# A change to a kernel

A Trainium2 kernel in raw Bass. Each change is traced through the code before it is run; then its result is given, and at the end why.

## The inputs

From the reference program:

~~~python
kernel_name = 'mk_decoder_postln_d1_seqx_r8_f45a67'
~~~

The reference program's inputs, by name, type and shape:

~~~text
x: float32 [64, 64, 128]
ctx_1024: float32 [64, 64, 128]
L0_attn_w_qc: float32 [128, 32]
L0_attn_w_qup: float32 [32, 512]
L0_attn_w_k: float32 [128, 64]
L0_attn_w_v: float32 [128, 64]
L0_attn_g_qnorm: float32 [64]
L0_attn_g_knorm: float32 [64]
L0_attn_w_gate: float32 [64, 3]
L0_attn_b_gate: float32 [3]
L0_attn_sink_logit: float32 [8]
L0_attn_w_out_group: float32 [2, 256, 64]
L0_attn_w_out: float32 [128, 128]
L0_xattn_Wq: float32 [128, 128]
L0_xattn_bq: float32 [128]
L0_xattn_Wk: float32 [128, 128]
L0_xattn_bk: float32 [128]
L0_xattn_Wv: float32 [128, 128]
L0_xattn_bv: float32 [128]
L0_xattn_Wo: float32 [128, 128]
L0_xattn_bo: float32 [128]
L0_ffn_norm_scale: float32 [128]
L0_ffn_gate_w: float32 [128, 8]
L0_ffn_gate_b: float32 [8]
L0_ffn_mlp1_w: float32 [8, 128, 512]
L0_ffn_mlp1_b: float32 [8, 512]
L0_ffn_mlp2_w: float32 [8, 256, 128]
L0_ffn_mlp2_b: float32 [8, 128]
~~~

## The kernel

This version passes the check below. Parts that the changes do not touch are left out, as marked.

~~~python
import math
import numpy as np
import concourse.bass as bass
from concourse import mybir
from concourse.alu_op_type import AluOpType as ALU
from contextlib import ExitStack
F32 = mybir.dt.float32
BF16 = mybir.dt.bfloat16
F32R = mybir.dt.float32r
U32 = mybir.dt.uint32
I32 = mybir.dt.int32
HIGH = 0xFFFFF000
ACT = mybir.ActivationFunctionType
AX = mybir.AxisListType
P = 128
T = 64
NEG = -1.0e30
CAP = 4096
TRASH = 2 * CAP
# ... lines 20 to 26 stand in the diff
LISTS = (0, 8 * P * SPLIT + P)
DISP = 8 * CAP + 2 * P
SIGMA7 = 1.0 / (1.0 + math.exp(-1.702 * 7.0))
class Count:
    def __init__(self, eng, sem):
        self.eng, self.sem, self.n, self.shift = eng, sem, 0, None
    def add(self, ins):
        self.n += 1
        ins.then_inc(self.sem, 1)
        return self.n
    def upto(self, n):
        self.eng.wait_ge(self.sem, n if self.shift is None else self.shift + n)
    def settle(self):
        self.upto(self.n)
class Tile:
    def __init__(self, at, lag):
        i, u, unroll, tiles = at
        self.i, self.c, self.unroll = i, u - lag, unroll
        self.static = isinstance(i, int)
        self.t = i * unroll + self.c
        self.live = not self.static or 0 <= self.t < tiles
        self.u2, self.u4 = self.c % 2, self.c % 4
    def wait(self, eng, sem, per=1):
        eng.wait_ge(sem, (self.t + 1) * per)
    def free(self, eng, sem, ahead, per=1):
        if not self.static or self.t >= ahead:
            eng.wait_ge(sem, (self.t + 1 - ahead) * per)
    def ring(self, sems, back=0):
        return sems[(self.c - back) % len(sems)]
    def wait_ring(self, eng, sems, per, back=0):
        if not self.static or self.t >= back:
            n = len(sems)
            eng.wait_ge(self.ring(sems, back), (self.i * (self.unroll // n) + (self.c - back) // n + 1) * per)
def both(eng, own, cross, offset, tiles):
    at = lambda s: (s // 4, s % 4, 4, tiles)
# ... lines 62 to 71 left out
    at = lambda s: (s // 4, s % 4, 4, tiles)
# ... lines 73 to 94 left out
def attention(nc, ctx, ps, x, xT, table, table64, table32, v_dram, x1, tiles, later, disp):
    H, D, W = 8, 64, 69
    GW = 4 * W
    def sb(name, shape, dt=F32):
        return ctx.enter_context(nc.sbuf_tensor("a_" + name, shape, dt))
    def sem(name):
        return ctx.enter_context(nc.semaphore("a_" + name))
# ... lines 102 to 106 left out
    tb, KB, kd, qT, VB = columns(later.high, 9 * 32, 4 * W, 4 * D, 8 * P, 8 * P)
# ... lines 108 to 115 left out
    KB = KB.rearrange("p (b q w) -> p b q w", b=2, q=2)
    kd = kd.rearrange("p (b h d) -> p b h d", b=2, h=2)
    qT = qT.rearrange("p (b c n) -> p b c n", b=2, c=4)
    VB = VB.rearrange("p (b q n) -> p b q n", b=4, q=2)
    E = later.weights.rearrange("p (b h d) -> p b h d", b=4, h=H)
    wqkv = tab[:, 0:640]
    gq, gk, gqc, wgate, bg, snk, cos, sin, maskf, idf = columns(
# ... lines 123 to 148 left out
    st = sb("st", [P, 6])
    mv = sb("mv", [P, 2, 2])
    ve = sb("ve", [P, 1])
    rs = sb("rs", [P, 2])
# ... lines 153 to 156 left out
    ps_y = ps[:, 1, 256:256 + P]
# ... lines 158 to 166 left out
    xT_in, v_spread, v_kept = ([sem(f"{k}{i}") for i in range(4)] for k in ("xT_in", "v_spread", "v_kept"))
    sined, scores_kept, gate_args = sem("sined"), sem("scores_kept"), sem("gate_args")
    projected, kqv_copied, squared = sem("projected"), sem("kqv_copied"), sem("squared")
# ... lines 170 to 173 left out
    summed, mT_copied, y_done, y_added = sem("summed"), sem("mT_copied"), sem("y_done"), sem("y_added")
    ln_var, ln_rstd, x1_done = sem("ln_var"), sem("ln_rstd"), sem("x1_done")
# ... lines 176 to 181 left out
    def sync(sp):
# ... lines 183 to 187 left out
        def load(t):
            if t >= 4:
                sp.wait_ge(projected, t - 3)
# ... lines 191 to 193 left out
        def slot(at):
# ... lines 195 to 211 left out
            b = Tile(at, 1)
            if b.live:
                b.wait(sp, kqv_copied)
                sp.dma_start(v_dram[bass.ds(b.t * P, P), :], qk[:, b.u4, 9, :]).then_inc(b.ring(v_kept), 16)
            e = Tile(at, 5)
# ... lines 217 to 226 stand in the diff
                sp.dma_start(xt[:, f.u2, :], x[bass.ds(f.t * P, P), :]).then_inc(f.ring(x_in), 16)
            g = Tile(at, 10)
            if g.live:
                g.wait(sp, x1_done)
                sp.dma_start(x1[bass.ds(g.t * P, P), :], xo[:, g.u2, :]).then_inc(g.ring(stored), 16)
        return slot
    def tensor(pe):
# ... lines 234 to 243 left out
        def slot(at):
# ... lines 245 to 253 left out
            if e.live:
# ... lines 255 to 259 left out
                for j in range(2):
                    nc.tensor.matmul(ps_S[:, j, :], idb[:, :], maskb[:, :], start=True, stop=False,
                                     skip_group_check=True)
# ... lines 263 to 271 left out
            if d.live:
# ... lines 273 to 279 left out
                nc.tensor.transpose(ps_kT, kd[:, d.u2, :, :].rearrange("p h d -> p (h d)"),
                                    idf[:, :]).then_inc(turned, 1)
            if k.live:
# ... lines 283 to 289 left out
                last.then_inc(y_done, 1)
            if a.live:
# ... lines 292 to 296 left out
                nc.tensor.matmul(flat[:, 512:640], xTt[:, a.u4, :], wqkv[:, 512:640],
                                 start=True, stop=True).then_inc(projected, 1)
                if a.t == 0:
                    output_product()
            if h.live:
# ... lines 302 to 308 stand in the diff
                        ps_mT.rearrange("p (c t) -> p c t", c=4)[:, :, D * q:D * q + D],
                        VB[:, h.u4, q, :], PT[:, :, D * q:D * q + D], start=True, stop=True)
                last.then_inc(summed, 1)
        return slot
    def scalar(act):
        act.wait_ge(prods, 1)
        nc.scalar.activation(wqkv[:, 0:512], ps_qT, ACT.Copy).then_inc(weights_kept, 1)
        def slot(at):
            a, d, e, h = (Tile(at, n) for n in (0, 3, 4, 7))
            if h.live:
                h.wait(act, P_turned)
                h.free(act, summed, 1)
                nc.scalar.activation(PT[:, :, :].rearrange("p c t -> p (c t)"), ps_PT,
                                     ACT.Copy).then_inc(PT_copied, 1)
            if d.live:
                d.wait(act, turned)
                d.free(act, scored, 2)
                nc.scalar.activation(qT[:, d.u2, :, :].rearrange("p c t -> p (c t)"), ps_qT,
                                     ACT.Copy).then_inc(qT_copied, 1)
# ... lines 328 to 336 left out
            if a.live:
                a.wait(act, projected)
                a.free(act, turned, 4)
                a.wait_ring(act, v_kept, 16, back=4)
                nc.scalar.activation(qk[:, a.u4, :, :], ps_qkv, ACT.Copy).then_inc(kqv_copied, 1)
                a.free(act, mean_sq, 2)
                nc.scalar.activation(sq[:, a.u2, :, 0:D], ps_qk, ACT.Square,
                                     scale=D ** -0.5).then_inc(squared, 1)
                if a.t == 0:
                    act.wait_ge(prods, 2)
                    nc.scalar.activation(wc[:, :, :].rearrange("p c n -> p (c n)"), ps_mT,
                                         ACT.Copy).then_inc(weights_kept, 1)
# ... lines 349 to 358 left out
    def gpsimd(pool):
        n = Count(pool, pool_n)
        G = nc.gpsimd
# ... lines 362 to 422 left out
    def vector(dve):
        n = Count(dve, dve_n)
        V = nc.vector
# ... lines 426 to 439 left out
        def slot(at):
# ... lines 441 to 508 left out
            if c.live:
# ... lines 510 to 512 left out
                V.scalar_tensor_tensor(kd[:, c.u2, :, :], qk[:, c.u4, 8:9, :].to_broadcast([P, 2, D]),
                                       rinv[:, c.u4, 8:9], gg[:, :, :], ALU.mult,
                                       ALU.mult).then_inc(k_normed, 1)
# ... lines 516 to 526 left out
            if f.live:
# ... lines 528 to 545 left out
                V.scalar_tensor_tensor(pc[:, f.u2, :, :], ex[:, f.u2, :, 0:2], 1.0 / 32,
                                       wt[:, :, 0:1].to_broadcast([P, H, 2]),
                                       ALU.mult, ALU.mult).then_inc(mixing, 1)
        return slot
    return sync, tensor, scalar, gpsimd, vector, stored
class Later:
# ... lines 552 to 558 stand in the diff
            return ctx.enter_context(nc.sbuf_tensor("l_" + name, shape, dt))
# ... lines 560 to 568 stand in the diff
        self.VB = sb("VB", [P, 4, 2, 8, 32])
        keys, weights = sb("keys", [P, 3072]), sb("weights", [P, 2048])
        shifted = sb("shifted", [P, 16 * P])
        self.keys, self.weights, self.shifted = keys[:, :], weights[:, :], shifted[:, :]
        self.R = sb("R", [P, 32, 2, ROW])
# ... lines 574 to 577 left out
        self.rs = sb("rs", [P, 32, 2])
# ... lines 579 to 586 left out
        self.onesb = sb("onesb", [P, P], BF16)
# ... lines 588 to 590 left out
        self.W1_high, self.W1_low = sem("W1_high"), sem("W1_low")
        self.all_filled = 16 * (self.FILLS + 1)
# ... lines 593 to 599 stand in the diff
        self.loads += [(self.W1[:, e:e + 2, :], ap["w1"][:, e:e + 2, :]) for e in range(0, E, 2)]
        self.all_loaded = 16 * len(self.loads)
# ... lines 602 to 616 stand in the diff
    def sb(name, shape, dt=F32):
        return ctx.enter_context(nc.sbuf_tensor("x_" + name, shape, dt))
    def sem(name):
        return ctx.enter_context(nc.semaphore("x_" + name))
    wq, wk, wv, wo, idf, hm = later.wq, later.wk, later.wv, later.wo, later.idf, later.hm
    bqc, bkc, bvc, VB, Braw = later.bqc, later.bkc, later.bvc, later.VB, later.Braw
    bo_raw, bo = later.bo_raw, later.bo
    bo_part, bo_rest = sb("bo_part", [72, 2, P], BF16), sb("bo_rest", [72, 2, P])
# ... lines 625 to 634 stand in the diff
    l2 = sb("l2", [P, 8, 8])
    m1, m2, r1, r2 = (sb(k, [P, 8]) for k in ("m1", "m2", "r1", "r2"))
# ... lines 637 to 653 left out
    er = sb("er", [P, 2])
    eri = sb("eri", [P, 2, 2], I32)
# ... lines 656 to 662 stand in the diff
    mx = sb("mx", [P, H])
    sh = later.shifted[:, 0:2 * H * T].rearrange("p (b h k) -> p b h k", b=2, h=H)
    E = later.weights.rearrange("p (b h k) -> p b h k", b=2, h=H)
    PT = sb("PT", [P, 8, P])
# ... lines 667 to 684 stand in the diff
    B_in = sem("B_in")
# ... lines 686 to 693 stand in the diff
    x_turned, x1T_ready, projected, q_ready, k_ready, v_projected, v_ready = (
        sem(n) for n in ("x_turned", "x1T_ready", "projected", "q_ready", "k_ready", "v_projected", "v_ready"))
    scored, shifted, exped = sem("scored"), sem("shifted"), sem("exped")
    P_turned, PT_ready, summed, normed = sem("P_turned"), sem("PT_ready"), sem("summed"), sem("normed")
    o_turned, oT_ready, y_done, y_added = (sem(n) for n in ("o_turned", "oT_ready", "y_done", "y_added"))
    ln_var, ln_rstd = sem("ln_var"), sem("ln_rstd")
    dve_n = sem("dve_n")
    scattered = later.scattered
    def step_of(at):
        return at[0] * U + at[1]
# ... lines 704 to 709 left out
    def send_row(pool, row):
# ... lines 711 to 713 left out
        if row == 0:
            pool.wait_ge(later.pattern_made, 3)
        pool.wait_ge(placed, B + 1)
        nc.gpsimd.indirect_dma_start(
            out=disp[:, :], out_offset=bass.IndirectOffsetOnAxis(ap=pos[:, B, k_, j:j + 1], axis=0),
# ... lines 719 to 729 stand in the diff
        def slot(at):
            a, h = (Tile(at, n) for n in (0, 9))
            if a.live:
                a.wait_ring(sp, x1_stored, 16)
                a.free(sp, x_turned, 4)
                sp.dma_start(xa[:, a.u4, :], x1[a.t * P:a.t * P + P, :]).then_inc(xa_in[a.u4], 16)
                a.free(sp, v_projected, 8)
                sp.dma_start(ct[:, a.t % 8, :], ctxT[:, a.t * P:a.t * P + P]).then_inc(ct_in[a.u4], 16)
            if a.static and a.t == 6:
                for r_ in (0, 32, 64):
# ... lines 740 to 761 stand in the diff
                f.wait(pe, exped)
                f.free(pe, PT_ready, 1)
                for c in range(8):
                    last = nc.tensor.transpose(ps_PT[:, c, :],
                                               E[:, f.u2, 2 * c:2 * c + 2, :].rearrange("p h k -> p (h k)"),
# ... lines 767 to 788 left out
            if a.live:
                nc.tensor.transpose(ps_x, xa[:, a.u4, :], idf[:, :]).then_inc(x_turned, 1)
            if h.live:
                nc.tensor.transpose(ps_oT, o_[:, h.u2, :], idf[:, :]).then_inc(o_turned, 1)
            if b.live:
                b.wait(pe, x1T_ready)
# ... lines 795 to 803 left out
                last.then_inc(v_projected, 1)
            if b.live:
# ... lines 806 to 824 stand in the diff
                B = last_of[z.t]
                size = BATCHES[B][1]
                if step_of(at) > WEAVE + 1:
                    pe.wait_ge(later.y_ready, step_of(at) - WEAVE - 1)
                pe.wait_ge(chosen, B + 1)
                pe.wait_ge(counted, B + 1)
                nc.tensor.matmul(ps_rank[:, 0:size, :], upper[:, :], ohs[:, B % 2, 0:size, :], start=True, stop=False,
                                 skip_group_check=True)
                last = nc.tensor.matmul(ps_rank[:, 0:size, :], later.onesb[:, :],
                                        cum[:, B + part_of(B), :].unsqueeze(1).to_broadcast([P, size, 8]), start=False,
                                        stop=False, skip_group_check=True)
                for i in range(size - 1):
                    last = nc.tensor.matmul(ps_rank[:, i + 1:size, :], later.onesb[:, :],
# ... lines 838 to 853 stand in the diff
                for c in range(8):
                    for q in range(2):
                        last = nc.tensor.matmul(ps_O[T * q:T * q + T, c, :], PT[:, c, T * q:T * q + T],
                                                VB[:, f.u4, q, c, :], start=True, stop=True)
                last.then_inc(summed, 1)
        def tally(part):
            B = (firsts, len(BATCHES))[part]
            pe.wait_ge(rank_read, B)
            pe.wait_ge(counted, B + 1)
            nc.tensor.matmul(ps_cnt, later.onesb[:, :], cum[:, B + part, :], start=True, stop=True).then_inc(tallied, 1)
# ... lines 864 to 870 stand in the diff
                act.wait_ge(gap, B + 1)
                nc.scalar.activation(e2[:, 0:size], df[:, 0:size], ACT.Exp).then_inc(gap_exp, 1)
            if e.live:
                e.wait(act, shifted)
                e.free(act, P_turned, 2)
                nc.scalar.activation(E[:, e.u2, :, :], sh[:, e.u2, :, :], ACT.Exp,
                                     scale=D ** -0.5).then_inc(exped, 1)
            if f.live:
                f.wait(act, P_turned)
                f.free(act, summed, 1)
                nc.scalar.activation(PT[:, :, :], ps_PT, ACT.Copy).then_inc(PT_ready, 1)
            if a.live:
# ... lines 883 to 890 stand in the diff
                nc.scalar.activation(oT[:, h.u2, :], ps_oT, ACT.Identity, bias=bvc[:, :]).then_inc(oT_ready, 1)
            if b.live:
                b.wait(act, projected)
                b.free(act, scored, 6)
                b.free(act, k_spread, 4)
                nc.scalar.activation(kT[:, b.u4, :], ps_k, ACT.Identity, bias=bkc[:, :]).then_inc(k_ready, 1)
                nc.scalar.activation(qT[:, b.t % 6, :], ps_q, ACT.Identity, bias=bqc[:, :]).then_inc(q_ready, 1)
            if v.live:
                v.wait(act, v_projected)
                v.free(act, summed, 4)
                for g in range(2):
                    s = slice(T * g, T * g + T)
                    last = nc.scalar.activation(
                        VB[s, v.u4, :, :, D * g:D * g + D],
# ... lines 905 to 914 stand in the diff
                                     scale=later.ns[:, :]).then_inc(W1_scaled, 1)
            if 2 <= w.t < 10:
                e_ = w.t - 2
                act.wait_ge(W1_cut, e_ + 1)
                nc.scalar.activation(later.W1h[:, e_, :], W1c[:, e_ % 2, :], ACT.Copy).then_inc(later.W1_high, 1)
            if w.t == 15:
                act.wait_ge(B_rest, 1)
                nc.scalar.activation(Bpart[:, 0, :], Braw[:, :], ACT.Copy).then_inc(B_part, 1)
                nc.scalar.activation(later.Bs[0:8, :], Braw[0:8, :], ACT.Copy).then_inc(later.B_made, 1)
            if w.t == 17:
                act.wait_ge(B_rest, 2)
                nc.scalar.activation(Bpart[:, 1, :], Brest[:, 0, :], ACT.Copy).then_inc(B_part, 1)
                nc.scalar.activation(later.Bs[32:40, :], Brest[32:40, 0, :], ACT.Copy).then_inc(later.B_made, 1)
            if w.t == 21:
                nc.scalar.activation(later.sel[:, :, :], later.pick[0:72, :].unsqueeze(2).to_broadcast([72, 8, P]),
                                     ACT.Copy).then_inc(later.B_made, 1)
            if w.t == 19:
                act.wait_ge(B_rest, 3)
                nc.scalar.activation(later.Bs[64:72, :], Brest[64:72, 1, :], ACT.Copy).then_inc(later.B_made, 1)
# ... lines 934 to 936 left out
    def gpsimd(pool):
        G = nc.gpsimd
        pool.wait_ge(later.loaded, later.all_loaded)
        pool.wait_ge(later.filled, later.all_filled)
        def slot(at):
            c, k, w = (Tile(at, n) for n in (3, 10, 3))
            if k.live:
# ... lines 944 to 947 left out
                G.tensor_tensor(later.rs[:, k.t, :], ve[:, k.u2, :], later.halfneg[:, 0:2],
                                ALU.pow).then_inc(ln_rstd, 1)
            if c.live:
                c.wait(pool, k_ready)
                c.free(pool, scored, 3)
                G.tensor_tensor(
# ... lines 954 to 956 left out
                    ALU.mult).then_inc(k_spread, 1)
# ... lines 958 to 965 left out
    def vector(dve):
        n = later.count = Count(dve, dve_n)
        mark = [0]
        V = nc.vector
# ... lines 970 to 976 stand in the diff
                    phase, B = i, last_of[z.t - i]
                    size = BATCHES[B][1]
            rank = y.t in last_of
            v_ = lambda ap: ap[:, 0:size]
            bc = lambda ap: ap[:, 0:size].unsqueeze(2).to_broadcast([P, size, 8])
            if phase >= 0:
                rb = later.rt[:, :].unsqueeze(1).to_broadcast([P, size, 8])
                lgB, eqB, eqrB, l2B = lg[:, B % 2, 0:size, :], eq[:, 0:size, :], eqr[:, 0:size, :], l2[:, 0:size, :]
                oh0, oh1, ohsB = oh[:, B % 2, 0, 0:size, :], oh[:, B % 2, 1, 0:size, :], ohs[:, B % 2, 0:size, :]
# ... lines 986 to 999 stand in the diff
                ysize = BATCHES[yB][1]
                dve.wait_ge(ranked, yB + 1)
                V.tensor_tensor(Rk[:, 0:ysize, :], ps_rank[:, 0:ysize, :],
                                later.eoff[part_of(yB)].unsqueeze(1).to_broadcast([P, ysize, 8]),
                                ALU.add).then_inc(rank_read, 1)
            if g.live:
                n.upto(n_rz)
                g.free(dve, o_turned, 2)
                V.tensor_tensor(o_[:, g.u2, :].rearrange("p (h d) -> p h d", d=D).rearrange("p (c h) d -> p c h d", h=2),
                                ps_O[:, :, 0:16].rearrange("p c (h d) -> p c h d", d=D),
                                rz[:, :].rearrange("p (c h) -> p c h", h=2).unsqueeze(3).to_broadcast([P, 8, 2, D]),
                                ALU.mult).then_inc(normed, 1)
            if k.live:
                k.wait(dve, y_done)
                dve.wait_ge(*fourth(xb_in, k.t))
                k.free(dve, row_ready, 2)
                V.tensor_tensor(r[:, k.u2, :], ps_y, xb[:, k.u4, :], ALU.add).then_inc(y_added, 1)
            if d.live:
                d.wait(dve, scored)
# ... lines 1019 to 1025 stand in the diff
            if phase == 1:
                n.upto(mark[0])
# ... lines 1028 to 1034 left out
            if rank:
                dve.wait_ge(rank_read, yB + 1)
# ... lines 1037 to 1073 left out
            if phase == 3:
                n.upto(mark[0])
                mark[0] = n.add(V.tensor_tensor(v_(p2), v_(p1), v_(e2), ALU.mult))
            if k.live:
                n.upto(n_mv)
                V.scalar_tensor_tensor(ve[:, k.u2, :], later.vscale[:, :], mv[:, k.u2, 1:2], later.voff[:, :],
# ... lines 1080 to 1086 stand in the diff
                n.upto(mark[0])
                mark[0] = n.add(V.tensor_reduce(v_(r1), eqrB, AX.X, ALU.max))
            if phase == 1:
                n.upto(mark[0])
# ... lines 1091 to 1095 left out
            if phase == 3:
# ... lines 1097 to 1101 left out
                mark[0] = n.add(V.tensor_copy(R[:, t0:t0 + size, 1, P + 1], v_(p2)))
                c_ = B + part_of(B)
                V.tensor_tensor(cum[:, c_ + 1, :], cum[:, c_, :], cred[:, :], ALU.add).then_inc(counted, 1)
            if w.t == 1:
# ... lines 1106 to 1112 stand in the diff
                    V.tensor_copy(bo[32 * i:32 * i + 1, :], source[32 * i:32 * i + 1, :]).then_inc(bo_made, 1)
                    if i < 2:
# ... lines 1115 to 1130 left out
                dve.wait_ge(B_part, 1)
                V.tensor_tensor(Brest[:, 0, :], Braw[:, :], Bpart[:, 0, :], ALU.subtract).then_inc(B_rest, 1)
# ... lines 1133 to 1141 stand in the diff
            V.tensor_scalar(ni[:, :], ps_cnt, float(P - 1), None, ALU.add).then_inc(tally_read, 1)
        def table(part):
# ... lines 1144 to 1156 left out
            n.settle()
            n.add(V.tensor_reduce(er[:, 1:2], wm[:, :], AX.X, ALU.add))
            V.tensor_scalar(eri[:, part, 0:1], er[:, 0:1], 7.0, None, ALU.min).then_inc(table_made, 1)
            n.settle()
# ... lines 1161 to 1166 stand in the diff
        later.double = double
        return slot, lambda: None
    return sync, tensor, scalar, gpsimd, vector, store_table, late, send_row
def experts(nc, ctx, ps, disp, block_table, Y, out, tiles, later, store_table, late, send_row):
    E, I = 8, 256
    NB, G, Q = 16, 4, 72
# ... lines 1173 to 1177 left out
    def sb(name, shape, dt=F32):
        return ctx.enter_context(nc.sbuf_tensor("m_" + name, shape, dt))
    def sem(name):
        return ctx.enter_context(nc.semaphore("m_" + name))
    W1h, W1l, Bs, sel, W2, idf = later.W1h, later.W1l, later.Bs, later.sel, later.W2, later.idf
# ... lines 1183 to 1195 left out
    st = sb("st", [P, 2, G, 6])
    mv = sb("mv", [P, 2, G, 2])
    ve = sb("ve", [P, 2, G])
    rs = sb("rs", [P, 2, G])
    xo = later.keys[:, 16 * P:24 * P].rearrange("p (b t n) -> p b t n", b=2, t=G)
    nmr = sb("nmr", [P, 2, G])
    ps_t = ps[:, 0:2, 0:2 * P].rearrange("p a (j n) -> p a j n", j=2)
# ... lines 1203 to 1205 left out
    ps_y = ps[:, 7, 0:2 * P].rearrange("p (j n) -> p j n", j=2)
    blk_in, kept = ([sem(f"{k}{i}") for i in range(4)] for k in ("blk_in", "kept"))
    t_turned, t_cut, t_high, t_low, up, gated, multiplied, h_ready, h_turned, hT_ready, down = (
        sem(k) for k in ("t_turned", "t_cut", "t_high", "t_low", "up", "gated", "multiplied", "h_ready",
                         "h_turned", "hT_ready", "down"))
    y_ready = later.y_ready
    rows_in = [sem(f"rows_in{i}") for i in range(groups)]
    stored = [sem(f"stored{i}") for i in range(2)]
    doubled, totalled, ln_var, ln_rstd, shifted, out_done = (
        sem(k) for k in ("doubled", "totalled", "ln_var", "ln_rstd", "shifted", "out_done"))
# ... lines 1216 to 1234 left out
    def sync(sp):
# ... lines 1236 to 1246 left out
        for p in range(PAIRS):
# ... lines 1248 to 1253 left out
            for j in range(2):
                b = 2 * p + j
                sp.dma_start(blk[:, b % NB, :], disp[bass.ds(rows[b], P), :]).then_inc(blk_in[p % 4], 16)
# ... lines 1257 to 1280 left out
    def tensor(pe):
# ... lines 1282 to 1286 left out
        def turn_rows(p):
# ... lines 1288 to 1290 left out
            for j in range(2):
                last = nc.tensor.transpose(ps_t[:, p % 2, j, :], blk[:, (2 * p + j) % NB, 0:P], idf[:, :])
            last.then_inc(t_turned, 1)
# ... lines 1294 to 1300 stand in the diff
            if p < PAIRS:
                pe.wait_ge(t_high, p + 1)
# ... lines 1303 to 1321 left out
            if q >= 0:
                if q >= 1:
                    pe.wait_ge(y_ready, q)
# ... lines 1325 to 1351 left out
        def finish():
            pe.wait_ge(y_ready, PAIRS)
            pe.wait_ge(doubled, tiles)
            for g in range(early, groups):
                nc.tensor.matmul(total(g), idf[:, :], later.XO[:, tiles_of(g), :], start=True, stop=False,
                                 skip_group_check=True)
            for g in range(early, groups):
                pe.wait_ge(rows_in[g], 32)
                nc.tensor.matmul(total(g), idf[:, :], Ya[:, tiles_of(g), :], start=False, stop=False, skip_group_check=True)
                nc.tensor.matmul(total(g), idf[:, :], Yb_late[:, tiles_of(g), :], start=False, stop=True,
                                 skip_group_check=True).then_inc(totalled, 1)
        return begin, pair, finish
    def scalar(act):
# ... lines 1365 to 1383 left out
        def pair(s):
# ... lines 1385 to 1391 left out
            if q >= 0:
# ... lines 1393 to 1399 left out
                last.then_inc(y_ready, 1)
# ... lines 1401 to 1406 left out
            if 0 <= u < PAIRS:
# ... lines 1408 to 1410 left out
                nc.scalar.activation(hT[:, u % 2, :, :], ps_h, ACT.Copy).then_inc(hT_ready, 1)
# ... lines 1412 to 1424 left out
    def gpsimd(pool):
# ... lines 1426 to 1431 left out
        def power(g):
            pool.wait_ge(ln_var, g + 1)
            if g >= 2:
# ... lines 1435 to 1441 stand in the diff
            for row in late:
                if pair_of(row) == q:
                    send_row(pool, row)
            pool.wait_ge(y_ready, q + 1)
# ... lines 1446 to 1458 left out
    def vector(dve):
        n = later.count
        V = nc.vector
        def split(p):
            dve.wait_ge(t_turned, p + 1)
# ... lines 1464 to 1471 left out
            V.tensor_tensor(tl[:, p % 2, :, :], ps_t[:, p % 2, :, :], tTc[:, p % 2, :, :], ALU.subtract).then_inc(t_low, 1)
        def shift(g):
            dve.wait_ge(ln_rstd, g + 1)
            if g >= 2:
                dve.wait_ge(out_done, g - 1)
            V.scalar_tensor_tensor(nmr[:, g % 2, :], mv[:, g % 2, :, 0], -1.0, rs[:, g % 2, :], ALU.mult,
                                   ALU.mult).then_inc(shifted, 1)
        def add(g):
            dve.wait_ge(rows_in[g], 32)
            dve.wait_ge(totalled, g + 1)
            mark[g] = n.add(V.tensor_tensor(Ya[:, tiles_of(g), :], Ya[:, tiles_of(g), :], Yb_early[:, tiles_of(g), :],
                                            ALU.add))
# ... lines 1484 to 1538 left out
def build(nc, ap, out):
    rows = ap["x"].shape[0]
    tiles = rows // P
# ... lines 1542 to 1544 left out
    v_dram, x1 = scratch("v_dram", (rows, T)), scratch("x1_dram", (rows, P))
# ... lines 1546 to 1548 left out
    with ExitStack() as ctx:
        later = Later(nc, ctx, ap)
        ps = ctx.enter_context(nc.psum_tensor("ps", [P, 8, 512], F32))
# ... lines 1552 to 1573 left out
def rope_tables():
# ... lines 1575 to 1578 left out
    return np.tile(np.concatenate([c, c], 1), (2, 1)), np.tile(np.concatenate([-s, s], 1), (2, 1))
def mask_table():
# ... lines 1581 to 1585 left out
    return np.tile(one, (1, 4)).astype(np.float32)
def head_mask_table():
    return (np.arange(P)[:, None] // 8 % 8 == np.arange(8)[None, :]).astype(np.float32)
# ... lines 1589 to 1594 left out
def kernel(**inputs):
# ... lines 1596 to 1599 left out
    a, xa, f = (lambda k, p=p: g["L0_" + p + k] for p in ("attn_", "xattn_", "ffn_"))
# ... lines 1601 to 1603 left out
    ident = np.eye(P, dtype=np.float32)
    arrays = {
        "x": x, "xT": x.T, "ctxT": g["ctx_1024"].reshape(-1, P).T,
        "table": np.concatenate([
            a("w_k"), a("w_v"), rows(a("g_qnorm")), rows(a("g_knorm")), twice(a("g_qnorm")[:, None]), twice(a("w_gate")),
            rows(a("b_gate")), rows(a("sink_logit")), cos, sin, mask_table(), ident], 1),
        "table64": np.concatenate([
# ... lines 1611 to 1617 stand in the diff
            *(at + P * np.arange(P, dtype=np.float32)[:, None] for at in LISTS), np.triu(np.ones((P, P), np.float32), 1),
            rows(np.array([1.0, 1.0 + 1e-5], np.float32)), rows(np.array([1e-5, 1e-10], np.float32)),
            f("mlp2_w").reshape(8, 2, P, P).transpose(2, 0, 1, 3).reshape(P, -1)], 1),
        "bo": xa("bo"), "w1": f("mlp1_w").reshape(8, P, 256, 2).transpose(1, 0, 3, 2).reshape(P, 8, 512),
# ... lines 1622 to 1631 left out
~~~

## The check

Each version is built for the chip and then run in the instruction-level simulator with its race detector on. The run must end, and the outputs must be finite and agree with the reference within bounds. A version can fail by a data race, a semaphore race, a deadlock, NaN or inf, wrong values, a read of memory that it has not written, or a refusal by the build. The simulator fills memory that was never written with NaN and refuses most reads of bytes that still belong to an earlier tile. The race detector takes semaphore waits and drains, with what follows from them, as order. Queue order serves between TensorE's matmuls and transposes, except in the row-tile case below; on another engine it does not order a compute instruction's write after an earlier compute instruction's read, whatever the distance. It also counts as data races, when nothing orders them, two engines on one PSUM bank and 32-partition quadrant, reads included; two matmuls from different row tiles of one tiling mode into one bank and quadrant; and two Pool instructions in which different Q7 cores both read or both write the same 16 partitions, the cores being counted from each operand's start partition. A wait on an engine's compute instruction covers its earlier compute instructions. Most reads of SBUF or PSUM bytes last written under another tensor's name are refused, padding included.

## Change 1, to the kernel above

~~~diff
--- before.py
+++ after.py
@@ -20,7 +20,8 @@
 ROW = P + 2
 SPLIT = 16
 OWN_LAG, CROSS_LAG, OFFSET = 10, 28, 34
-WEAVE = 44
+WEAVE = 42
+GATED = P + 8
 PARTS = ((0, SPLIT), (SPLIT, CAP // P - SPLIT))
 PART_PAIRS = tuple(n + 4 for t, n in PARTS)
 PAIRS = sum(PART_PAIRS)
@@ -217,10 +218,10 @@
             if e.live:
                 e.wait_ring(sp, v_kept, 16)
                 e.free(sp, summed, 4)
-                for q in range(2):
-                    for h in range(2):
-                        sp.dma_start(VB[D * h:D * h + D, e.u4, q, D * h:D * h + D],
-                                     v_dram[bass.ds(e.t * P + D * q, D), :]).then_inc(e.ring(v_spread), 16)
+                for h in range(2):
+                    sp.dma_start(VB[D * h:D * h + D, e.u4, :, D * h:D * h + D],
+                                 v_dram[e.t * P:e.t * P + P, :].rearrange("(q k) d -> k q d", q=2)
+                                 ).then_inc(e.ring(v_spread), 16)
             f = Tile(at, 7)
             if f.live:
                 f.free(sp, y_added, 2)
@@ -302,7 +303,7 @@
                 if h.t == 0:
                     pe.wait_ge(weights_kept, 2)
                 h.wait(pe, PT_copied)
-                h.wait_ring(pe, v_spread, 64)
+                h.wait_ring(pe, v_spread, 32)
                 h.free(pe, mT_copied, 1)
                 for q in range(2):
                     last = nc.tensor.matmul(
@@ -552,7 +553,7 @@
     FILL = 16
     FILLS = 8 * CAP // (P * FILL)
     CHUNK = P * FILL
-    WIDTH = 5 * P + 8 + 4 + 6 * 8 + 3 + P + 4 + 8 * 2 * P
+    WIDTH = 5 * P + 8 + 8 + 1 + 4 + 6 * 8 + 3 + P + 4 + 8 * 2 * P
     def __init__(self, nc, ctx, ap):
         E, I = 8, 256
         def sb(name, shape, dt=F32):
@@ -560,9 +561,9 @@
         def sem(name):
             return ctx.enter_context(nc.semaphore("l_" + name))
         self.table = sb("table", [P, self.WIDTH])
-        (self.idf, self.wq, self.wk, self.wv, self.wo, self.hm, self.bqc, self.bkc, self.bvc, self.ns, self.gw, self.gb,
+        (self.idf, self.wq, self.wk, self.wv, self.wo, self.hm, self.bo_col, self.bqc, self.bkc, self.bvc, self.ns, self.gw, self.gb,
          self.rt, eoff0, eoff1, self.pick, self.bcol, brow0, brow1, self.upper, self.vscale, self.voff, w2) = columns(
-             self.table[:, :], P, P, P, P, P, 8, 1, 1, 1, 1, E, E, E, E, E, E, 1, 1, 1, P, 2, 2, E * 2 * P)
+             self.table[:, :], P, P, P, P, GATED, 8, 1, 1, 1, 1, 1, E, E, E, E, E, E, 1, 1, 1, P, 2, 2, E * 2 * P)
         self.eoff, self.brow = (eoff0, eoff1), (brow0, brow1)
         self.bo_raw, self.bo = sb("bo_raw", [72, P]), sb("bo", [72, P], BF16)
         self.Braw = sb("Braw", [72, 640])
@@ -593,7 +594,7 @@
         self.table_stored = [sem(f"table_stored{i}") for i in range(2)]
         self.scattered = [sem(f"scattered{i}") for i in range(2)]
         self.B_made = sem("B_made")
-        self.y_ready, self.tT_ready = sem("y_ready"), sem("tT_ready")
+        self.y_ready = sem("y_ready")
         part = -(-self.WIDTH // 4)
         self.loads = [(self.bo_raw[r:r + 1, :], ap["bo"].rearrange("(a d) -> a d", a=1)) for r in (0, 32, 64)]
         self.loads += [(self.table[:, c:min(c + part, self.WIDTH)], ap["later_table"][:, c:min(c + part, self.WIDTH)]) for c in range(0, self.WIDTH, part)]
@@ -602,15 +603,16 @@
 def cross_attention(nc, ctx, ps, x1, x1_stored, ctxT, biases, disp, block_table, tiles, later):
     H, D, T = 16, 8, 64
     U, LAG = 4, CROSS_LAG
-    BATCHES = ((0, 8), (8, 8), (16, 4), (20, 4), (24, 4), (28, 4))
+    TALLY = tiles + 2
+    BATCHES = tuple((t, 4) for t in range(0, tiles, 4))
     last_of = {t + n - 1: i for i, (t, n) in enumerate(BATCHES)}
     batch_of = {t + j: i for i, (t, n) in enumerate(BATCHES) for j in range(n)}
     firsts = sum(t < SPLIT for t, n in BATCHES)
     part_of = lambda B: 0 if B < firsts else 1
     scatter_at, sent = {}, 0
     for step in range(tiles + LAG):
-        placed_rows = 2 * sum(n for t, n in BATCHES if step >= t + n + 18)
-        some = min(placed_rows - sent, 2 if step < tiles + 3 else 3) if step < tiles + 10 else 0
+        placed_rows = 2 * sum(n for t, n in BATCHES if step >= t + n + 16)
+        some = min(placed_rows - sent, 2 if step < tiles + 4 else 1) if step < tiles + 10 else 0
         scatter_at[step] = range(sent, sent + some)
         sent += some
     late = range(sent, 2 * tiles)
@@ -625,10 +627,9 @@
     W1c = sb("W1c", [P, 2, 512])
     Brest = sb("Brest", [72, 2, 640])
     Bpart = sb("Bpart", [72, 2, 640], BF16)
-    gw = sb("gw", [P, 8])
+    gates, gw, ones, woT = sb("gates", [P, 8]), sb("gw", [P, 8]), sb("ones", [P, P]), sb("woT", [P, P])
     upper = sb("upper", [P, P], BF16)
     R = later.R
-    tT = sb("tT", [P, 2, P])
     lg = sb("lg", [P, 2, 8, 8])
     eq = sb("eq", [P, 8, 8])
     eqr = sb("eqr", [P, 8, 8])
@@ -656,7 +657,7 @@
     wv2 = wv.rearrange("p (c g d) -> p c g d", g=2, d=D)
     xa = sb("xa", [P, 4, P])
     ct = sb("ct", [P, 8, P])
-    x1T = sb("x1T", [P, 2, P])
+    x1T = sb("x1T", [P, 12, P])
     kT = sb("kT", [P, 4, P])
     qT = sb("qT", [P, 6, P])
     KB = later.keys.rearrange("p (b q c k) -> p b q c k", b=3, q=2, c=8)
@@ -667,18 +668,18 @@
     rz = sb("rz", [P, H])
     o_ = sb("o", [P, 2, P])
     oT = sb("oT", [P, 2, P])
-    xb = sb("xb", [P, 4, P])
-    r = sb("r", [P, 2, P])
+    xb = sb("xb", [P, 4, GATED])
+    r = sb("r", [P, 2, GATED])
     st = sb("st", [P, 6])
     mv = sb("mv", [P, 2, 2])
     ve = sb("ve", [P, 2, 2])
-    ps_x, ps_y, ps_oT = ps[:, 0, 0:P], ps[:, 0, P:2 * P], ps[:, 0, 2 * P:3 * P]
+    ps_x, ps_oT, ps_y = ps[:, 0, 0:P], ps[:, 0, P:2 * P], ps[:, 0, 2 * P:2 * P + GATED]
     ps_q, ps_k = ps[:, 2, 0:P], ps[:, 2, P:2 * P]
     ps_v = ps[:, 2, 2 * P:3 * P].rearrange("p (b f) -> p b f", b=2)
     ps_S = ps[:, 3:5, :].rearrange("p a (h k) -> p (a h) k", k=T)
     ps_PT = ps[:, 5:7, :].rearrange("p a (c t) -> p (a c) t", t=P)
     ps_O = ps[:, 7, 0:256].rearrange("p (c n) -> p c n", n=32)
-    ps_t, ps_lg, ps_cnt = ps[:, 1, 0:P], ps[:, 7, 256:264], ps[:, 7, 336:344]
+    ps_gates, ps_woT, ps_cnt = ps[:, 1, 0:16], ps[:, 1, P:2 * P], ps[:, 7, 336:344]
     ps_rank = ps[:, 7, 272:336].rearrange("p (j e) -> p j e", e=8)
     bo_made, prepared, W1_scaled, W1_cut, B_part, B_rest = (
         sem(k) for k in ("bo_made", "prepared", "W1_scaled", "W1_cut", "B_part", "B_rest"))
@@ -686,8 +687,7 @@
     xa_in, ct_in = ([sem(f"{k}{i}") for i in range(4)] for k in ("xa_in", "ct_in"))
     xb_in = [sem(f"xb_in{i}") for i in range(4)]
     k_spread = sem("k_spread")
-    row_ready, t_turned, logits, lg_kept = (sem(k) for k in ("row_ready", "t_turned", "logits", "lg_kept"))
-    tT_ready = later.tT_ready
+    row_ready, gate_sums, lg_kept = (sem(k) for k in ("row_ready", "gate_sums", "lg_kept"))
     gap, gap_exp, chosen, counted, ranked, rank_read, placed = (
         sem(k) for k in ("gap", "gap_exp", "chosen", "counted", "ranked", "rank_read", "placed"))
     table_made, tallied, tally_read = sem("table_made"), sem("tallied"), sem("tally_read")
@@ -719,11 +719,10 @@
             in_=R[:, t, k_, :], in_offset=None).then_inc(scattered[part_of(B)], 16)
     def bank_read(pe, n):
         if n == 2:
-            pe.wait_ge(lg_kept, tiles)
             pe.wait_ge(rank_read, len(BATCHES) - 1)
+        if n == tiles + 15 - WEAVE:
+            pe.wait_ge(rank_read, len(BATCHES))
         if n == tiles + 17 - WEAVE:
-            pe.wait_ge(rank_read, len(BATCHES))
-        if n == tiles + 19 - WEAVE:
             pe.wait_ge(tally_read, 2)
     later.bank_read = bank_read
     def sync(sp):
@@ -740,22 +739,26 @@
                     sp.dma_start(Braw[r_:r_ + 8, :], biases).then_inc(B_in, 16)
             if h.live:
                 h.free(sp, y_added, 4)
-                sp.dma_start(xb[:, h.u4, :], x1[h.t * P:h.t * P + P, :]).then_inc(h.ring(xb_in), 16)
+                sp.dma_start(xb[:, h.u4, 0:P], x1[h.t * P:h.t * P + P, :]).then_inc(h.ring(xb_in), 16)
         return slot, lambda: store_table(sp, 0)
     def tensor(pe):
         pe.wait_ge(later.loaded, later.all_loaded)
         pe.wait_ge(later.cleared, 9)
         def slot(at):
-            a, b, w, d, f, h, k, m, o, z = (Tile(at, n) for n in (0, 1, 4, 5, 7, 9, 10, 12, 13, 17))
+            a, b, w, d, f, h, k, z = (Tile(at, n) for n in (0, 1, 4, 5, 7, 9, 10, 15))
             if k.live:
                 if k.t == 0:
                     pe.wait_ge(bo_made, 3)
+                    pe.wait_ge(prepared, 3)
                 k.wait(pe, oT_ready)
                 k.free(pe, y_added, 1)
                 before = Tile(at, 1)
                 if before.live:
                     before.wait(pe, x1T_ready)
-                nc.tensor.matmul(ps_y, later.onesb[0:72, :], bo[:, :], start=True, stop=False, skip_group_check=True)
+                nc.tensor.matmul(ps_y[:, 0:P], later.onesb[0:72, :], bo[:, :], start=True, stop=False,
+                                 skip_group_check=True)
+                nc.tensor.matmul(ps_y[:, P:GATED], x1T[:, k.t % 12, :], gw[:, :], start=False, stop=False,
+                                 skip_group_check=True)
                 nc.tensor.matmul(ps_y, oT[:, k.u2, :], wo[:, :], start=False, stop=True,
                                  skip_group_check=True).then_inc(y_done, 1)
             if f.live:
@@ -806,19 +809,21 @@
                 before = Tile(at, 5)
                 if before.live:
                     before.wait(pe, v_ready)
-                nc.tensor.matmul(ps_q, wq[:, :], x1T[:, b.u2, :], start=True, stop=True)
+                nc.tensor.matmul(ps_q, wq[:, :], x1T[:, b.t % 12, :], start=True, stop=True)
                 nc.tensor.matmul(ps_k, wk[:, :], ct[:, b.t % 8, :], start=True, stop=True).then_inc(projected, 1)
-            if m.live:
-                m.wait(pe, row_ready)
-                m.free(pe, tT_ready, 1)
-                nc.tensor.transpose(ps_t, R[:, m.t, 0, 0:P], idf[:, :]).then_inc(t_turned, 1)
+            if step_of(at) == 6:
+                pe.wait_ge(prepared, 1)
+                nc.tensor.transpose(ps_woT, wo[:, 0:P], idf[:, :])
+                nc.tensor.matmul(ps_gates[:, 0:8], ones[:, :], gates[:, :], start=True, stop=True).then_inc(gate_sums, 1)
+            if step_of(at) == 8:
+                pe.wait_ge(prepared, 2)
+                nc.tensor.matmul(ps_gates[:, 0:8], woT[:, :], gw[:, :], start=True, stop=True)
+                nc.tensor.matmul(ps_gates[:, 8:16], ones[:, :], gw[:, :], start=True, stop=True).then_inc(gate_sums, 1)
             before = Tile(at, 8)
             if before.live:
                 before.wait(pe, normed)
-            if step_of(at) == tiles + 6:
+            if step_of(at) == TALLY + 1:
                 pe.wait_ge(tally_read, 1)
-            if o.live:
-                o.free(pe, lg_kept, 1)
             if z.t - 1 in last_of:
                 pe.wait_ge(rank_read, last_of[z.t - 1] + 1)
             if z.t in last_of:
@@ -838,16 +843,11 @@
                                             ohs[:, B % 2, i, :].unsqueeze(1).to_broadcast([P, size - 1 - i, 8]),
                                             start=False, stop=(i == size - 2), skip_group_check=True)
                 last.then_inc(ranked, 1)
-            if step_of(at) == tiles + 5:
+            if step_of(at) == TALLY:
                 tally(0)
-            if step_of(at) == tiles + 18:
+            if step_of(at) == tiles + 16:
                 pe.wait_ge(later.y_ready, step_of(at) - WEAVE - 1)
                 tally(1)
-            if o.live:
-                if o.t == 0:
-                    pe.wait_ge(prepared, 1)
-                o.wait(pe, tT_ready)
-                nc.tensor.matmul(ps_lg, tT[:, o.u2, :], gw[:, :], start=True, stop=True).then_inc(logits, 1)
             if f.live:
                 f.wait(pe, PT_ready)
                 f.wait(pe, v_ready)
@@ -864,7 +864,7 @@
         return slot, lambda: None
     def scalar(act):
         def slot(at):
-            a, b, v, e, f, h, m, w, z = (Tile(at, n) for n in (0, 1, 4, 6, 7, 9, 12, 1, 16))
+            a, b, v, e, f, h, w, z = (Tile(at, n) for n in (0, 1, 4, 6, 7, 9, 1, 14))
             if z.t in last_of:
                 B = last_of[z.t]
                 size = BATCHES[B][1]
@@ -883,8 +883,8 @@
                 a.wait(act, x_turned)
                 if h.live:
                     h.wait(act, o_turned)
-                a.free(act, projected, 2)
-                nc.scalar.activation(x1T[:, a.u2, :], ps_x, ACT.Copy).then_inc(x1T_ready, 1)
+                a.free(act, y_done, 12)
+                nc.scalar.activation(x1T[:, a.t % 12, :], ps_x, ACT.Copy).then_inc(x1T_ready, 1)
             if h.live:
                 h.wait(act, o_turned)
                 h.free(act, y_done, 2)
@@ -905,10 +905,6 @@
                         ps_v[s, :, :].rearrange("p b (c d) -> p b c d", d=D),
                         ACT.Copy)
                 last.then_inc(v_ready, 1)
-            if m.live:
-                m.wait(act, t_turned)
-                m.free(act, logits, 2)
-                nc.scalar.activation(tT[:, m.u2, :], ps_t, ACT.Copy).then_inc(tT_ready, 1)
             if 0 <= w.t < 8:
                 e_ = w.t
                 nc.scalar.activation(later.W1[:, e_, :], later.W1[:, e_, :], ACT.Copy,
@@ -970,7 +966,7 @@
         dve.wait_ge(later.loaded, later.all_loaded)
         dve.wait_ge(later.filled, later.all_filled)
         def slot(at):
-            d, g, k, l, o, w, v, z, y = (Tile(at, m) for m in (5, 8, 10, 11, 14, 1, 2, 14, 18))
+            d, g, k, l, w, v, z, y = (Tile(at, m) for m in (5, 8, 10, 11, 1, 2, 12, 16))
             phase = -1
             for i in range(4):
                 if z.t - i in last_of:
@@ -986,14 +982,9 @@
             if g.live:
                 g.wait(dve, summed)
                 n_rz = n.add(V.reciprocal(rz[:, :].rearrange("p (c h) -> p c h", h=2), ps_O[:, :, 16:18]))
-            if o.live:
-                o.wait(dve, logits)
-                oB = batch_of[o.t]
-                V.tensor_tensor(lg[:, oB % 2, o.t - BATCHES[oB][0], :], ps_lg, later.gb[:, :],
-                                ALU.add).then_inc(lg_kept, 1)
-            if step_of(at) == tiles + 6:
+            if step_of(at) == TALLY + 1:
                 count(0)
-            if step_of(at) == tiles + 19:
+            if step_of(at) == tiles + 17:
                 count(1)
             if rank:
                 yB = last_of[y.t]
@@ -1019,7 +1010,7 @@
                 n_mx = n.add(V.tensor_reduce(mx[:, :], ps_S, AX.X, ALU.max))
             if k.live:
                 k.wait(dve, y_added)
-                n_st = n.add(V.bn_stats(st[:, :], r[:, k.u2, :]))
+                n_st = n.add(V.bn_stats(st[:, :], r[:, k.u2, 0:P]))
             if phase == 0:
                 dve.wait_ge(lg_kept, BATCHES[B][0] + size)
                 mark[0] = n.add(V.tensor_reduce(v_(m1), lgB, AX.X, ALU.max))
@@ -1080,7 +1071,10 @@
                                        ALU.mult, ALU.add).then_inc(ln_var, 1)
             if l.live:
                 l.wait(dve, ln_rstd)
-                V.tensor_scalar(R[:, l.t, :, 0:P], r[:, l.u2, :].unsqueeze(1).to_broadcast([P, 2, P]),
+                lB = batch_of[l.t]
+                V.scalar_tensor_tensor(lg[:, lB % 2, l.t - BATCHES[lB][0], :], r[:, l.u2, P:GATED],
+                                       later.rs[:, l.t, 1:2], later.gb[:, :], ALU.mult, ALU.add).then_inc(lg_kept, 1)
+                V.tensor_scalar(R[:, l.t, :, 0:P], r[:, l.u2, 0:P].unsqueeze(1).to_broadcast([P, 2, P]),
                                 mv[:, l.u2, 0:1], later.rs[:, l.t, 1:2], ALU.subtract,
                                 ALU.mult).then_inc(row_ready, 1)
             if phase == 0:
@@ -1106,7 +1100,22 @@
                 n.add(V.tensor_copy(upper[:, :], later.upper[:, :]))
                 n.add(V.memset(one8[:, :], 1.0))
                 V.memset(cum[:, :, :], 0.0).then_inc(counted, 1)
-                V.tensor_scalar(gw[:, :], later.gw[:, :], later.ns[:, :], None, ALU.mult).then_inc(prepared, 1)
+                n.add(V.memset(ones[:, :], 1.0))
+            if w.t == 4:
+                n.settle()
+                V.tensor_scalar(gates[:, :], later.gw[:, :], later.ns[:, :], None, ALU.mult).then_inc(prepared, 1)
+            if w.t == 6:
+                dve.wait_ge(gate_sums, 1)
+                n.add(V.tensor_copy(woT[:, :], ps_woT))
+                n.add(V.tensor_scalar(ones[:, :], ones[:, :], later.bo_col[:, :], None, ALU.mult))
+                n.settle()
+                V.scalar_tensor_tensor(gw[:, :], ps_gates[:, 0:8], -1.0 / P, gates[:, :], ALU.mult,
+                                       ALU.add).then_inc(prepared, 1)
+            if w.t == 8:
+                dve.wait_ge(gate_sums, 2)
+                n.add(V.tensor_copy(xb[:, :, P:GATED], ps_gates[:, 8:16].unsqueeze(1).to_broadcast([P, 4, 8])))
+                n.settle()
+                V.tensor_copy(wo[:, P:GATED], ps_gates[:, 0:8]).then_inc(prepared, 1)
             for i, source in enumerate((bo_raw[:, :], bo_rest[:, 0, :], bo_rest[:, 1, :])):
                 if w.t == 2 + 2 * i:
                     n.settle()
@@ -1133,9 +1142,9 @@
             if w.t == 18:
                 dve.wait_ge(B_part, 2)
                 V.tensor_tensor(Brest[:, 1, :], Brest[:, 0, :], Bpart[:, 1, :], ALU.subtract).then_inc(B_rest, 1)
-            if step_of(at) == tiles + 6:
+            if step_of(at) == TALLY + 1:
                 table(0)
-            if step_of(at) == tiles + 19:
+            if step_of(at) == tiles + 17:
                 table(1)
         def count(part):
             dve.wait_ge(tallied, part + 1)
@@ -1161,6 +1170,7 @@
             V.tensor_scalar(eri[:, part, 1:2], er[:, 1:2], later.brow[part], float(LISTS[part] + 8 * cap), ALU.add,
                             ALU.min).then_inc(table_made, 1)
         def double():
+            dve.wait_ge(ln_rstd, tiles)
             n.add(V.reciprocal(later.c2[:, :], later.rs[:, :, 1]))
             n.settle()
             n.add(V.scalar_tensor_tensor(later.c2[:, :], later.rs[:, :, 0], 2.0, later.c2[:, :], ALU.mult, ALU.mult))
@@ -1294,7 +1304,6 @@
         def begin():
             load_experts(0)
             turn_rows(0)
-            pe.wait_ge(later.tT_ready, tiles)
             turn_rows(1)
         def pair(s):
             p, q, u = s, s - 2, s - 1
@@ -1435,7 +1444,7 @@
                 pool.wait_ge(out_done, g - 1)
             G_.tensor_tensor(rs[:, g % 2, :], ve[:, g % 2, :], later.halfneg[:, :], ALU.pow).then_inc(ln_rstd, 1)
         def pair_of(row):
-            return 0 if row < 48 else 1 + (row - 48) // 2 if row < 56 else row - 50
+            return 0 if row < 44 else 1 + 2 * (row - 44) // 3
         for q in range(PAIRS):
             if q == 0:
                 pool.wait_ge(t_turned, 2)
@@ -1611,7 +1620,7 @@
             *a("w_out_group").transpose(0, 2, 1), *a("w_out").reshape(2, T, P)], 1),
         "table32": np.concatenate([a("w_qc").T, a("w_qup")], 1),
         "later_table": np.concatenate([
-            ident, xa("Wq"), xa("Wk"), xa("Wv"), xa("Wo"), head_mask_table(), xa("bq")[:, None], xa("bk")[:, None],
+            ident, xa("Wq"), xa("Wk"), xa("Wv"), xa("Wo"), np.zeros((P, 8), np.float32), head_mask_table(), xa("bo")[:, None], xa("bq")[:, None], xa("bk")[:, None],
             xa("bv")[:, None], f("norm_scale")[:, None], f("gate_w"), rows(f("gate_b")), rank_table(),
             *(rows(np.float32(at) + n * P * np.arange(8, dtype=np.float32)) for at, (t, n) in zip(LISTS, PARTS)), expert_rows(),
             np.arange(P, dtype=np.float32)[:, None],
~~~

### Trace

1. Hunks in order.
- `WEAVE` 44→42; `GATED = 136`.
- Value spread: two DMAs per tile instead of four; wait 64→32.
- `WIDTH` +9; `wo` widened to 136 columns; new `bo_col`. `tT_ready` deleted.
- `BATCHES` becomes eight batches of 4; `TALLY = tiles + 2`; scatter schedule changed.
- New `gates`, `ones`, `woT`; `tT` gone; `x1T` has 12 slots; `xb`, `r` are 136 wide.
- Bank 0: `ps_oT` at 128, `ps_y` at 256:392. Bank 1: `ps_gates`, `ps_woT`; `ps_t` gone, and `ps_lg` gone from bank 7.
- `gate_sums` is new; `t_turned`, `logits` are gone.
- `bank_read` shifted by 2 without its `lg_kept` wait.
- PE, ACT and DVE blocks m and o removed; z and y lags drop by 2.
- DVE builds the folded gate; logits are computed in l.
- `begin` loses its `tT_ready` wait; `pair_of` and the host table change.

2. Spread DMA. Each h writes 64 partitions × q 2 × 64 columns from rows `(q k)`. Two DMAs of 16 give 32 per ring visit, matching `wait_ring(pe, v_spread, 32)`. The partition stays dim 0. Closed.

3. Table. Columns P,P,P,P,136,8,1,1,1,1,1 match the host list: Wo, zeros(8), head mask, bo, bq, bk, bv, norm_scale. The extra 8+1 equals the `WIDTH` growth. Closed.

4. Is the folded gate ordered? DVE step 5 (w.t=4) settles `ones`, then gives prepared 1; PE step 6 waits for it and gives gate_sums 1. DVE step 7 copies `woT`, scales `ones`, settles, then gives prepared 2. PE step 8 gives gate_sums 2; DVE step 9 fills `xb[:, :, 128:136]`, settles, writes `wo[:, 128:136]` and gives prepared 3. PE step 10 waits for 3. Every new operand is written first. The x1 DMA touches only `xb` columns 0:128. Algebra: centred gw gives (x1 + o·wo + bo)·gw, scaled by rstd in l, plus gb. Consistent.

5. Does `ps_y` accumulate properly? The start=True matmul over columns 0:128 clears the bank's bits and sets its own columns'; the gw matmul finds clear bits at 384:392 and overwrites; the `wo` matmul adds to all 136. The Trainium skill's PSUM page states this rule for flags 0. The three are consecutive. Closed.

6. `x1T` reuse: ACT at tile 12 waits y_done ≥ 1, and y of tile 0 was the last reader. PE queue completion covers the projection. Closed.

7. Is bank 1 free of self-attention at cross step 6? With OFFSET 34 that pairs with own step 40; attention's `ps_y` is in bank 1. PE waits prepared 1, from DVE cross step 5, covering earlier DVE instructions. The lag of attention's add and the order of own and cross slots are left out; not decided here.

8. Batches. Batch 0 is complete at l step 14; phases 0–3 run at steps 15–18; batch 1 at 19–22, so phases never overlap. PE ranks at last+15, DVE reads at last+16. `lg` slot reuse at step 19 sits behind ln_rstd of tile 8, which follows DVE work of step 18. `cum` needs index 9; its declaration is left out. Closed on printed lines.

9. Tally 0 at PE step 34 follows batch 4's rank matmul (19+15=34) in bank 7. Could DVE read `ps_rank` while the tally writes? At DVE step 35 `count(0)` waits `tallied` before `ranked` is waited for, so no. PE step 35 then waits tally_read 1 and rank_read 5 before its f block writes `ps_O`. Closed.

10. Tail of bank 7. Step 46: rank of batch 7 after y_ready 3. n=5 is step 47: rank_read 8. Step 48: tally after y_ready 5. n=7 is step 49: tally_read 2. All shift with WEAVE. Closed.

11. Scatter: steps 20–35 send 2 each = 32, steps 36–41 one each, so late is 38..63. `pair_of` maps 38–43 to 0 and 63 to 1+38//3 = 13. Each row is covered once. Closed.

12. Which waits left with block m on PE? At step s it did `m.wait(pe, row_ready)` for tile s−12. For tile 31 that is step 43, just before the old WEAVE of 44. row_ready of tile 31 comes after DVE's `V.tensor_tensor(r..., ps_y, xb...)` for that tile, so it also covered the last read of `ps_y` in bank 0.

13. Who covers it now? PE writes y of tile 31 at step 41 after `k.free(pe, y_added, 1)`, meaning tile 30. The other printed PE waits of step 41: z.t=26, and neither 26 nor 25 is in `last_of`; f, d, h and `Tile(at, 8)` are past tile 31. So no printed wait of step 41 is for y_added = 32.

14. What does PE do next? `begin` calls `turn_rows(0)`, transposing into `ps_t[:, 0, ...]`, bank 0 columns 0:256, all quadrants. Where does it fall? The step 46 rank waits y_ready 3, which needs pair 4 (q=2) already issued. Pair n must therefore be issued ahead of cross slot WEAVE+n, so `begin` lies after slot 41 and before slot 42's `chosen` wait.

15. Could a data chain close it? `turn_rows(0)` needs blocks of part 0: its scatters end at Pool step 35 and its table at DVE step 35. Neither follows DVE step 41. SP's last y_added wait is h.t=31, for 28. Lines 1288–1290 and 1248–1253 are left out; the printed lines show no y_added handed to `experts`.

16. So the DVE read of `ps_y` (bank 0, columns 256:392) for tile 31 and the PE transpose into bank 0 columns 0:256 are unordered. The PSUM page says disjoint columns of one bank and quadrant still collide.

17. The deleted `tT_ready` wait itself guarded bank 1; that bank's last read is now DVE step 9, covered by prepared 3. Only bank 0 is exposed.

18. Weighing: steps 2–6 and 8–11 close. The fault expected first is the bank 0 conflict of step 16, which the detector would report whatever the timing; the residual doubt is the hidden waits in `turn_rows` and SP's loader. Forecast: a data race.

Verdict before the run: it fails with a data race (chance of passing: 30 in 100).

### Result

The version passed the check. It also gave the right result on a Trainium2 chip.

## Why change 1 passed

A near version failed with a data race:

~~~text
RaceCondition: Single-core race (core 0)
WRITE(x_r) without proper synchronization with prior op READ(x_r) which is DVE instruction #1397, but this WRITE is only synchronized with DVE instructions through #1396.
Prior Instruction I-16507 : DVE TensorScalarPtr out=[dt.float32@x_lg_set+64:[[128, 128], [1, 8]]] in=[dt.float32@x_r_set+128:[[272, 128], [1, 8]], dt.float32@l_rs_set+57:[[64, 128], [1, 1]], dt.float32@l_table_set+669:[[2892, 128], [1, 8]]] op0=AluOpType.mult reverse0=False op1=AluOpType.add reverse1=False apply_transpose=False is_tensor_scalar_addr=False is_scalar_tensor_tensor=True is_tensor_tensor_scan=False negate_second_output=False  update:S[x_lg_kept]++1
[cut]
~~~

From that version to this one:

~~~diff
--- before.py
+++ after.py
@@ -1072,10 +1072,10 @@
             if l.live:
                 l.wait(dve, ln_rstd)
+                lB = batch_of[l.t]
+                V.scalar_tensor_tensor(lg[:, lB % 2, l.t - BATCHES[lB][0], :], r[:, l.u2, P:GATED],
+                                       later.rs[:, l.t, 1:2], later.gb[:, :], ALU.mult, ALU.add).then_inc(lg_kept, 1)
                 V.tensor_scalar(R[:, l.t, :, 0:P], r[:, l.u2, 0:P].unsqueeze(1).to_broadcast([P, 2, P]),
                                 mv[:, l.u2, 0:1], later.rs[:, l.t, 1:2], ALU.subtract,
                                 ALU.mult).then_inc(row_ready, 1)
-                lB = batch_of[l.t]
-                V.scalar_tensor_tensor(lg[:, lB % 2, l.t - BATCHES[lB][0], :], r[:, l.u2, P:GATED],
-                                       later.rs[:, l.t, 1:2], later.gb[:, :], ALU.mult, ALU.add).then_inc(lg_kept, 1)
             if phase == 0:
                 n.upto(mark[0])
~~~

The change adds another reader of `r` in block l: the logits instruction reads columns 128:136 of the two-slot buffer. It could most easily have broken at slot reuse. DVE overwrites slot `k.u2` with `V.tensor_tensor(r[:, k.u2, :], ps_y, xb[:, k.u4, :], ALU.add)`, whose slot wait is `k.free(dve, row_ready, 2)`, which for tile t waits for the row_ready of tile t−2. That increment sits on the `V.tensor_scalar(R...)`. Here the logits `scalar_tensor_tensor` stands before it, so by the check's rule that a wait on an engine's compute instruction covers its earlier compute instructions, row_ready covers both reads.

In the near version the logits instruction came after. The message names it: input `x_r_set+128` (slot 0, column 128), `l_rs_set+57` (tile 28) and output `x_lg_set+64` (slot 1, entry 0), reported as DVE #1397. The later write to `x_r`, likely tile 30's, is ordered only through #1396, likely the `tensor_scalar` carrying row_ready. DVE queue order does not order a write after an earlier read for the check, so this was a race. Up to tile 29 the `n.upto(n_rz)` of block g, which comes before that write in the same step, also covers the read; block g ends at step 39, and tile 30 is written at step 40, which fits the tile 28 that the message names. The deciding rule comes from the check's text and the message.

The folded gate itself is an algebraic rearrangement of the old logits; only rounding can differ.

The trace in hindsight. Steps 12 to 16 gave the wrong forecast. The removed `m.wait(pe, row_ready)` and the missing printed wait for y_added 32 before `turn_rows(0)` are read correctly. But step 16 went from "no printed wait" to "unordered", although step 15 had noted that the head of `turn_rows` is not printed. No race was reported there; which wait orders bank 0 is not shown.

The place no step visited is the reuse of `r`. Step 1 lists it as widened, and step 4 names the logits in l, but no step set the new read `r[:, l.u2, P:GATED]` against `k.free(dve, row_ready, 2)`. The printed order, logits first and the `row_ready` instruction second, shows that the slot is released only after both reads. Step 8 checked the reuse of `lg` but not that of `r`.

The recounts hold: 38 rows sent by step 41, 26 late, and row 63 sent at pair 13.

To carry over. When a change adds a reader to a ring buffer, find the semaphore that frees the slot and check that the instruction carrying its increment comes after the new read, even on the same Vector queue.
